# A change to a kernel

A Trainium2 kernel in raw Bass. Each change is traced through the code before it is run; then its result is given, and at the end why.

## The inputs

From the reference program:

~~~python
kernel_name = 'mk_gnn_preln_d4_gnn_r32_ca0c15'
~~~

The reference program's inputs, by name, type and shape:

~~~text
x: float32 [3125, 256]
src: int32 [53125]
dst: int32 [53125]
edge_attr_64: float32 [53125, 64]
L0_gnn_Wp1: float32 [256, 256]
L0_gnn_bp1: float32 [256]
L0_gnn_Wm1: float32 [256, 512]
L0_gnn_bm1: float32 [256]
L0_gnn_Wm2: float32 [256, 512]
L0_gnn_bm2: float32 [256]
L0_gnn_Wm3: float32 [256, 512]
L0_gnn_bm3: float32 [256]
L0_gnn_ln2_g: float32 [256]
L0_gnn_ln2_b: float32 [256]
L0_gnn_ln3_g: float32 [256]
L0_gnn_ln3_b: float32 [256]
L1_gnn_W_dis: float32 [16, 256]
L2_gnn_W1: float32 [256, 256]
L2_gnn_b1: float32 [256]
L2_gnn_W2: float32 [256, 256]
L2_gnn_b2: float32 [256]
L3_gnn_W1: float32 [320, 256]
L3_gnn_b1: float32 [256]
L3_gnn_W2: float32 [256, 256]
L3_gnn_b2: float32 [256]
L3_gnn_Wg: float32 [320, 256]
L3_gnn_bg: float32 [256]
L3_gnn_gamma: float32 [256]
L3_gnn_beta: float32 [256]
~~~

## The kernel

This version passes the check below. Parts that the changes do not touch are left out, as marked.

~~~python
import concourse.bass as bass
from concourse import mybir
from contextlib import ExitStack
N_NODES, N_EDGES, D, D_EDGE, D_Q = 3125, 53125, 256, 64, 16
P = 128
TILES = (N_NODES + P - 1) // P
ROWS = TILES * P
STEPS = 416
EDGES = P * STEPS
G = 4
GROUPS = STEPS // G
PAIRS = STEPS // 2
FIRST_PART = 12
TAB_DMAS = -(-TILES // 4)
OF_SLOT = [7, 6, 6, 6]
RING = 4
Q_FIRST = 2 * RING * G
IDX_RING = 8
BIG = 3.0e38
EPS = 1e-5
W_TAB = [D, D, D, D + D_Q, D, 2 * D]
W_STATE = [D, D, D, D + 2, D, D]
MAX, WSUM, SUM, MLP = "max", "weighted sum", "sum", "gated mlp"
KIND = [MAX, MAX, MAX, WSUM, SUM, MLP]
(M_PROJ, M_A_H, M_A_P, M_B_H, M_B_P, M_C_H, M_C_P, M_Q, M_S_H, M_S_P, M_EDGE) = range(11)
POOLED = (M_A_P, M_B_P, M_C_P, M_S_P)
BY_DVE = POOLED + (M_S_H,)
WGT_AT = {M_PROJ: 0, M_A_H: 2, M_A_P: 4, M_B_H: 6, M_B_P: 8, M_C_H: 10, M_C_P: 12, M_S_H: 14, M_S_P: 16}
BIASES = {M_PROJ: [0], M_A_H: [1], M_B_H: [2], M_C_H: [3], M_S_H: [4, 5], M_EDGE: [6, 7]}
B_CORE = 8
STAGE_W = {M_Q: D_Q, M_EDGE: 2 * D}
def build(nc, dram, out):
    f32, i32, bf16, f32r = mybir.dt.float32, mybir.dt.int32, mybir.dt.bfloat16, mybir.dt.float32r
    ALU, ACT, AX = mybir.AluOpType, mybir.ActivationFunctionType, mybir.AxisListType
    ds = bass.ds
    ctx = ExitStack()
    with ctx:
        def sb(name, shape, dt=f32):
            return ctx.enter_context(nc.sbuf_tensor(name, shape, dt))
        def sem(name):
            return ctx.enter_context(nc.semaphore(name))
        X = sb("X", [P, TILES * D])
        H = sb("H", [P, TILES * D])
        PG_W = STEPS * D_Q
        PG = sb("PG", [P, PG_W])
        RING_W = RING * G * 2 * D
        arena = sb("arena", [P, RING_W + 4272])
        state = sb("state", [P, RING * G, D + 2])
        with nc.sbuf_tensor("wgt_early", [P, 14, D], f32) as wgt_early:
# ... lines 50 to 73 left out
        Q = sb("Q", [P, TILES * D_Q])
# ... lines 75 to 96 left out
        rn = sb("rn", [P, TILES])
        def slots(at, n, w):
            return arena[:, at:at + n * w].rearrange("p (s w) -> p s w", w=w)
        ring_mlp = slots(0, RING * G, 2 * D)
        ring_wide = slots(0, RING * G, D + D_Q)
        ring_one = slots(0, RING * G, D)
        RINGS = {MAX: ring_one, SUM: ring_one, WSUM: ring_wide, MLP: ring_mlp}
        Y = arena[:, RING * G * D:RING * G * D + TILES * D]
        after = RING * G * D + TILES * D
# ... lines 106 to 108 left out
        HOT_W = P + 32
# ... lines 110 to 118 left out
        tp = [ctx.enter_context(nc.psum_tensor(f"tp{i}", [P, 512], f32)) for i in range(2)]
        mm_pair = ctx.enter_context(nc.psum_tensor("mm_pair", [P, 1024], f32))
        mm = [mm_pair[:, 0:512], mm_pair[:, 512:1024]]
        core = [ctx.enter_context(nc.psum_tensor(f"core{i}", [P, 512], f32)) for i in range(2)]
        tailT = ctx.enter_context(nc.psum_tensor("tailT", [P, 512], f32))
        tailU = ctx.enter_context(nc.psum_tensor("tailU", [P, 512], f32))
# ... lines 125 to 144 left out
        tp_ready, at_ready, mm_ready, mm_used = (sem(n) for n in ("tp_ready", "at_ready", "mm_ready", "mm_used"))
# ... lines 146 to 148 left out
        var_ready, sd_ready, norm_ready = sem("var_ready"), sem("sd_ready"), sem("norm_ready")
# ... lines 150 to 155 left out
        h_sum, h_scaled, x_sum = sem("h_sum"), sem("h_scaled"), sem("x_sum")
# ... lines 157 to 170 left out
        hT_hi, hT_lo = (attr_split[:, i, :].rearrange("p (s w) -> p s w", w=2 * P) for i in range(2))
        def weights(at, n=1):
            return wgt_early[:, at:at + n, :] if at < 14 else wgt[:, at - 14:at - 14 + n, :]
        def col(t, k, w, n=None):
            n = w if n is None else n
            return t[:, k * w:k * w + n] if isinstance(k, int) else t[:, ds(k * w, n)]
        def tile_of(t, k):
            return t[:, k:k + 1] if isinstance(k, int) else t[:, ds(k, 1)]
        def wait(eng, s, v):
            if not isinstance(v, int) or v > 0:
                eng.wait_ge(s, v)
        def wait_paced(eng, s, v):
            wait(eng, s, v)
            if not isinstance(v, int):
                eng.sem_inc(pace)
        def tiles(eng, body, peel=1, between=None):
            for k in range(4 * peel):
                body(k, k % 4)
            for first, end in ((peel, FIRST_PART // 4), (FIRST_PART // 4, TILES // 4)) if between else ((peel, TILES // 4),):
                if first == FIRST_PART // 4:
                    between()
                with eng.Fori(first, end) as r:
                    for i in range(4):
                        body(r * 4 + i, i)
            body(TILES - 1, 0)
        def groups(eng, body, unroll, after_first=None):
            for g in range(unroll):
                body(g, g)
            if after_first:
                after_first()
            with eng.Fori(1, GROUPS // unroll) as r:
                for i in range(unroll):
                    body(r * unroll + i, i)
        def consumer(m):
            return (mm_used if m in BY_DVE else out_act), TILES * sum((i in BY_DVE) == (m in BY_DVE) for i in range(m))
        Q_BASE, EDGE_BASE = consumer(M_Q)[1], consumer(M_EDGE)[1]
        def earlier(g, slot, h, lag):
            d = (h - lag) // 2
            return g * 2 + (h - lag), g + d, (slot + d) % RING, (h - lag) % 2
        def used_rows(ps, g):
            return (msg_done, g * (G // 2)) if KIND[ps] == MLP else (state_done, ps * STEPS + g * G)
        def state_rows(ps):
            t = dram["states_wide"] if W_STATE[ps] > D else dram["states"]
            return t
        @block.sync
        def _(sp):
            for c in range(5):
                sp.dma_start(X[:, :].rearrange("p (k w) -> p k w", w=D)[:, 5 * c:5 * c + 5, :],
                             dram["x"].rearrange("(k p) w -> p k w", p=P)[:, 5 * c:5 * c + 5, :]).then_inc(x_in[c], 16)
            sp.dma_start(dst_prev[:, :], dram["dst"]).then_inc(dst_in, 16)
            for row in (0, D_EDGE):
                sp.dma_start(raw_wattr[row:row + D_EDGE, :, :], dram["w_attr"]).then_inc(small_in, 16)
            sp.dma_start(weights(0, 2), dram["w_proj"]).then_inc(small_in, 16)
            for at, name in ((2, "w_l0a"), (6, "w_l0b"), (10, "w_l0c"), (14, "w_sage")):
                sp.dma_start(weights(at, 4), dram[name]).then_inc(w_in, 16)
            for t, name in ((wq[:, :, :], "w_q"), (wedge[:, :, :], "w_edge")):
                sp.dma_start(t, dram[name]).then_inc(w_in, 16)
# ... lines 228 to 232 left out
            for i in range(2 * D_Q):
                half = STEPS // 2
                sp.dma_start(dram["q_edge"][0:EDGES, :].rearrange("(p t) w -> p (t w)", t=STEPS)[:, i * half:(i + 1) * half],
                             zeros[:, 0:half]).then_inc(zero_out, 16)
            def table(ps, src, s, first):
                for k in range(0, TILES, 4):
                    n = min(4, TILES - k)
                    wait(sp, s, first + k + n)
                    sp.dma_start(dram[f"table{ps}"][k * P:(k + n) * P, 0:D].rearrange("(k p) w -> p k w", p=P),
                                 src[:, k * D:(k + n) * D].rearrange("p (k w) -> p k w", w=D)).then_inc(tab_out[ps], 16)
            idx_per = GROUPS // IDX_RING
            def load_idx(g, slot):
                piece = dram["src"][g] if isinstance(g, int) else dram["src"][ds(g, 1)].rearrange("a p k -> (a p) k")
                sp.dma_start(idx[:, slot * G:slot * G + G], piece).then_inc(idx_in[slot], 16)
            def first_indices():
                for g in range(IDX_RING):
                    load_idx(g, g)
# ... lines 250 to 252 left out
                def dump(g, slot):
                    wait(sp, state_done, ps * STEPS + g * G + G)
                    piece = rows[:, g * G * w:(g + 1) * G * w] if isinstance(g, int) else rows[:, ds(g * (G * w), G * w)]
                    sp.dma_start(piece.rearrange("p (t w) -> p t w", w=w),
                                 state[:, slot * G:slot * G + G, 0:w]).then_inc(dumped[slot], 16)
                def load_attr(g, slot):
                    piece = dram["attr"][g] if isinstance(g, int) else dram["attr"][ds(g, 1)].rearrange("a p k -> (a p) k")
                    for row in (0, D_EDGE):
                        sp.dma_start(attr_raw[row:row + D_EDGE, slot, :], piece).then_inc(attr_in[slot], 16)
# ... lines 262 to 265 left out
                def body(g, slot):
                    if lag and not (isinstance(g, int) and g + 2 > GROUPS):
                        wait(sp, attr_done, g + 1)
                        load_attr(g + 2, slot % 2)
                    if not isinstance(g, int) or g >= lag:
                        dump(g - lag, (slot - lag) % RING)
                        if not isinstance(g, int) or g - lag + IDX_RING < GROUPS:
                            wait(sp, *used_rows(ps, g - lag + 1))
                            load_idx(g - lag + IDX_RING, (slot - lag) % IDX_RING)
# ... lines 275 to 311 left out
            def edge_table(k, slot):
                wait(sp, out_act, EDGE_BASE + k + 1)
                rows = dram["table5"][k * P:(k + 1) * P, :] if isinstance(k, int) else dram["table5"][ds(k * P, P), :]
                sp.dma_start(rows, ring_mlp[:, slot, :]).then_inc(tab5_out[slot], 16)
# ... lines 316 to 357 left out
                def attr_low(g, slot):
                    wait_paced(pool, attr_hi, g + 1)
                    low = attr_split[0:D_EDGE, slot % 2, :]
                    pool.tensor_tensor(low, attr_raw[0:D_EDGE, slot % 2, :], low.bitcast(f32), ALU.subtract).then_inc(attr_done, 1)
                def body(g, slot):
                    base = (ps * per + 1) * 16
                    wait_paced(pool, idx_in[slot], base if isinstance(g, int) else (g // IDX_RING) * 16 + base)
                    if not (isinstance(g, int) and g < RING):
                        wait_paced(pool, *used_rows(ps, g - (RING - 1)))
                    rs = slot % RING
                    for i in range(G):
                        pool.indirect_dma_start(RINGS[KIND[ps]][:, rs * G + i, 0:w], None, dram[f"table{ps}"],
                                                bass.IndirectOffsetOnAxis(idx[:, slot * G + i:slot * G + i + 1], 0)
                                                ).then_inc(rows_in[rs], 16)
                    if ps == 5:
                        attr_low(g, slot)
# ... lines 374 to 410 left out
                    def add_beta(k, slot):
                        wait_paced(pool, h_norm, 5 * TILES + k + 1)
                        x = col(X, k, D)
                        pool.tensor_tensor(x, x, lnw[:, 5, :], ALU.add).then_inc(beta_added, 1)
# ... lines 415 to 418 left out
        def _(pe):
            def stage(m, ready):
                w, base = STAGE_W.get(m, D), m * TILES
                used, used_base = consumer(m)
                src = PG if m in POOLED else H
                def transposes(k, slot):
                    ready(k, slot)
                    wait(pe, at_ready, base + max(k - 1, 0))
                    if m == M_EDGE:
                        wait(pe, at_low, k - 1)
                    for c in range(2):
                        last = nc.tensor.transpose(tp[slot % 2][:, c * P:(c + 1) * P],
                                                   src[:, k * D + c * P:k * D + c * P + P], ident[:, :])
                    last.then_inc(tp_ready, 1)
                def multiply(k, slot):
                    wait(pe, at_ready, base + k + 1)
                    if k == 0 and m > 0:
                        before, before_base = consumer(m - 1)
                        wait(pe, before, before_base + TILES)
                    wait(pe, used, used_base + max(k - 1, 0))
                    o = mm[slot % 2][:, 0:w]
                    rows = BIASES.get(m, [])
                    if m == M_EDGE:
                        wait(pe, at_low, k + 1)
                        for n, (left, right) in enumerate(((hT_hi, wedge_hi), (hT_hi, wedge_lo), (hT_lo, wedge_hi))):
                            for c in range(2):
                                nc.tensor.matmul(o, left[:, slot % 2, c * P:(c + 1) * P], right[:, c, :],
                                                 start=(n == c == 0), stop=False)
                        last = nc.tensor.matmul(o, bias_rows[:, :], bias[:, rows[0] * D:(rows[-1] + 1) * D], start=False, stop=True)
                    else:
                        for c in range(2):
                            rhs = wq[:, c, :] if m == M_Q else weights(WGT_AT[m] + c)[:, 0, :]
                            last = nc.tensor.matmul(o, aT[:, slot % 2, c, :], rhs, start=(c == 0), stop=(c == 1 and not rows))
                        for n, b in enumerate(rows):
                            last = nc.tensor.matmul(o, bias_rows[:, :], bias[:, b * D:(b + 1) * D], start=False,
                                                    stop=(n == len(rows) - 1))
                    last.then_inc(mm_ready, 1)
                for k in range(TILES):
                    transposes(k, k % 4)
                    if k:
                        multiply(k - 1, (k - 1) % 4)
                multiply(TILES - 1, 0)
            def nothing(k, slot):
                pass
            def pooled(ps):
                def ready(k, slot):
                    n = OF_SLOT[slot]
                    wait(pe, pooled_in[slot], (k // 4) * 16 + 16 * (ps * n + 1))
                return ready
# ... lines 468 to 470 left out
                def body(g, slot):
                    wait(pe, hot_done, g * G + G)
                    for i in range(G):
                        row = hot[:, slot * G + i, :]
                        last = nc.tensor.matmul(o, row[:, 0:P], row[:, P:P + TILES], start=False, stop=False)
                    last.then_inc(hot_used, 1)
# ... lines 477 to 500 left out
                def attr_part(u, g, slot, h):
                    if h == 0:
                        wait(pe, attr_done, g + 1)
                    wait(pe, z_done, u)
                    for i in range(2):
                        rows = attr_split[:, slot % 2, (2 * h + i) * P:(2 * h + i + 1) * P]
                        nc.tensor.matmul(mm[i], rows, wattr_hi[:, :], start=True, stop=False)
                        last = nc.tensor.matmul(mm[i], rows, wattr_lo[:, :], start=False, stop=True)
                    last.then_inc(z_ready, 1)
                def hidden_T(u, slot, h):
                    wait(pe, z_done, u + 1)
                    wait(pe, hT_done, u - 1)
                    wait(pe, hid_low, u - 1)
                    for i in range(2):
                        for c in range(2):
                            last = nc.tensor.transpose(tp[h][:, (2 * i + c) * P:(2 * i + c + 1) * P],
                                                       ring_mlp[:, slot * G + 2 * h + i, c * P:(c + 1) * P], ident[:, :])
                    last.then_inc(hT_ready, 1)
                def core_part(u, slot, h):
                    wait(pe, hid_low, u + 1)
                    wait(pe, msg_done, u - 1)
                    for i in range(2):
                        o = core[h][:, i * D:(i + 1) * D]
                        for n, (left, right) in enumerate(((hid_hi, w2_hi), (hid_hi, w2_lo), (hid_lo, w2_hi))):
                            for c in range(2):
                                nc.tensor.matmul(o, left[:, h, (2 * i + c) * P:(2 * i + c + 1) * P], right[:, c, :],
                                                 start=(n == c == 0), stop=False)
                        last = nc.tensor.matmul(o, bias_rows[:, :], bias[:, B_CORE * D:(B_CORE + 1) * D], start=False, stop=True)
                    last.then_inc(core_ready, 1)
                def body(g, slot):
                    for h in range(2):
                        attr_part(g * 2 + h, g, slot, h)
                        for lag, part in ((1, hidden_T), (2, core_part)):
                            u, _, s, hh = earlier(g, slot, h, lag)
                            if not isinstance(u, int) or u >= 0:
                                part(u, s, hh)
# ... lines 537 to 543 left out
            pe.wait_ge(small_in, 16 * 3)
            stage(M_PROJ, lambda k, slot: wait(pe, h_norm, k + 1))
            pe.wait_ge(w_in, 16 * 12)
            stage(M_A_H, nothing)
            counts()
            tail(0)
            stage(M_A_P, pooled(0))
            stage(M_B_H, lambda k, slot: wait(pe, relu_done, k + 1))
            tail(1)
            stage(M_B_P, pooled(1))
            stage(M_C_H, lambda k, slot: wait(pe, out_dve, k + 1))
            tail(2)
            stage(M_C_P, pooled(2))
            stage(M_Q, lambda k, slot: wait(pe, h_norm, 3 * TILES + k + 1))
            tail(3)
            stage(M_S_H, lambda k, slot: wait(pe, h_norm, 4 * TILES + k + 1))
            tail(4)
            stage(M_S_P, pooled(4))
            pe.wait_ge(wedge_set, 2)
            stage(M_EDGE, lambda k, slot: wait(pe, h_norm, 5 * TILES + k + 1))
            pe.wait_ge(wattr_set, 2)
            edge_mlp()
            tail(5)
        @block.scalar
        def _(act):
            def normalised(func, src, dst, k):
                nc.scalar.activation(col(dst, k, D), col(src, k, D), func, bias=tile_of(nmr, k),
                                     scale=tile_of(rstd, k)).then_inc(h_norm, 1)
            def stage(m, output, norm=None, between=None):
                base = m * TILES
                def copy_T(k, slot):
                    wait(act, tp_ready, base + k + 1)
                    if isinstance(k, int):
                        wait(act, mm_ready, base + max(k - 1, 0))
                    else:
                        wait(act, mm_ready, base + k - 1)
                    to = hT_hi[:, slot % 2, :] if m == M_EDGE else aT[:, slot % 2, :, :].rearrange("p c n -> p (c n)")
                    nc.scalar.activation(to, tp[slot % 2][:, 0:2 * P], ACT.Copy).then_inc(at_ready, 1)
                lag = 2 if norm else 0
                if norm:
                    act.wait_ge(norm_ready, norm[0])
                def body(k, slot):
                    if norm and not (isinstance(k, int) and k >= TILES):
                        normalised(norm[1], norm[2], H, k)
                    if not isinstance(k, int) or k >= lag:
                        copy_T(k - lag, (slot - lag) % 4)
                    if output and (not isinstance(k, int) or k > lag):
                        output(k - lag - 1, (slot - lag - 1) % 4)
                tiles(act, body, between=between)
                for k in range(TILES, TILES + lag):
                    body(k, k % 4)
                if output:
                    output(TILES - 1, 0)
            def root(n, first=0, end=TILES):
                act.wait_ge(var_ready, n)
                nc.scalar.activation(sd[:, first:end], mv[:, 1, first:end], ACT.Sqrt,
                                     bias=eps_t[:, 0:1]).then_inc(sd_ready, 1)
            def normalise(n, func, src, dst):
                act.wait_ge(norm_ready, n)
                tiles(act, lambda k, slot: normalised(func, src, dst, k))
            def product_to(m, dst, func):
                def output(k, slot):
                    wait(act, mm_ready, m * TILES + k + 1)
                    nc.scalar.activation(col(dst, k, D), mm[slot % 2][:, 0:D], func).then_inc(out_act, 1)
                return output
            def relu_y(k, slot):
                wait(act, mm_used, consumer(M_A_P)[1] + k + 1)
                nc.scalar.activation(col(H, k, D), col(Y, k, D), ACT.Relu).then_inc(relu_done, 1)
            def weigh_rows():
                def body(g, slot):
                    wait(act, dot_done, g + 1)
                    wait(act, state_done, 3 * STEPS + (g - (RING - 1)) * G if not isinstance(g, int) else (3 * STEPS + (g - (RING - 1)) * G if g >= RING else 0))
                    for i in range(G):
                        s = slot * G + i
                        last = nc.scalar.activation(weighted[:, s, 0:D], ring_wide[:, s, 0:D], ACT.Copy,
                                                    scale=weighted[:, s, D:D + 1])
                        last.then_inc(wrow_done, 1)
                groups(act, body, RING)
            def edge_gates():
                def attr_high(g, slot):
                    wait(act, attr_in[slot % 2], (g - slot % 2) * 16 + 32)
                    wait(act, z_ready, g * 2 - 2)
                    nc.scalar.activation(attr_split[:, slot % 2, :], attr_raw[:, slot % 2, :], ACT.Copy).then_inc(attr_hi, 1)
                def gate(u, slot, h):
                    wait(act, z_done, u + 1)
                    z = ring_mlp[:, slot * G + 2 * h:slot * G + 2 * h + 2, D:2 * D]
                    nc.scalar.activation(z, z, ACT.Sigmoid).then_inc(sig_done, 1)
                def hidden(u, slot, h):
                    wait(act, hT_ready, u + 1)
                    wait(act, core_ready, u - 1)
                    nc.scalar.activation(hid_hi[:, h, :], tp[h][:, :], ACT.Relu).then_inc(hT_done, 1)
                attr_high(0, 0)
                def body(g, slot):
                    for h in range(2):
                        u, _, s, hh = earlier(g, slot, h, 1)
                        if not isinstance(u, int) or u >= 0:
                            gate(u, s, hh)
                            hidden(u, s, hh)
                        if h == 0:
                            attr_high(g + 1, slot + 1)
                groups(act, body, RING)
                gate(PAIRS - 1, RING - 1, 1)
                hidden(PAIRS - 1, RING - 1, 1)
            for row in (0, 32):
                act.dma_start(raw_bias[row:row + 1, :, :], dram["bias"]).then_inc(bias_in, 16)
            act.wait_ge(consts, 14)
            for row in (0, 32):
                nc.scalar.activation(bias_rows[row:row + 1, :], ones_sq[row:row + 1, :], ACT.Copy).then_inc(bias_set, 1)
            act.wait_ge(bias_in, 16 * 2)
            for row in (32, 0):
                nc.scalar.activation(bias[row:row + 1, :].rearrange("p (b w) -> p b w", w=D), raw_bias[row:row + 1, :, :],
                                     ACT.Copy).then_inc(bias_hi, 1)
            def second_part():
                root(2, FIRST_PART, TILES)
                act.wait_ge(norm_ready, 2)
            root(1, 0, FIRST_PART)
            stage(M_PROJ, product_to(M_PROJ, PG, ACT.Relu), (1, ACT.Relu, X), second_part)
            stage(M_A_H, product_to(M_A_H, Y, ACT.Copy))
            stage(M_A_P, relu_y)
            stage(M_B_H, product_to(M_B_H, Y, ACT.Copy))
            stage(M_B_P, None)
            root(3)
            normalise(3, ACT.Identity, H, H)
            stage(M_C_H, product_to(M_C_H, Y, ACT.Copy))
            stage(M_C_P, None)
            root(4)
            normalise(4, ACT.Identity, H, H)
            root(5)
            def scaled_q(k, slot):
                wait(act, mm_ready, M_Q * TILES + k + 1)
                nc.scalar.activation(col(Q, k, D_Q), mm[slot % 2][:, 0:D_Q], ACT.Copy, scale=0.25).then_inc(out_act, 1)
            stage(M_Q, scaled_q, (5, ACT.Relu, X))
            weigh_rows()
            root(6)
            normalise(6, ACT.Relu, X, H)
            stage(M_S_H, None)
            stage(M_S_P, None)
            root(7)
            def staged(k, slot):
                wait(act, mm_ready, M_EDGE * TILES + k + 1)
                if not (isinstance(k, int) and k < 4):
                    wait(act, tab5_out[slot], (k // 4) * 16)
                nc.scalar.activation(ring_mlp[:, slot, :], mm[slot % 2][:, :], ACT.Copy).then_inc(out_act, 1)
            stage(M_EDGE, staged, (7, ACT.Relu, X))
            edge_gates()
            root(8)
            normalise(8, ACT.Identity, H, H)
        @block.vector
        def _(dve):
            v = nc.vector
            steps = [0]
            def prep(ins):
                steps[0] += 1
                ins.then_inc(prep_step, 1)
                dve.wait_ge(prep_step, steps[0])
            at = {"base": 0, "n": 0}
            def chained(ins, wait=wait):
                at["n"] += 1
                ins.then_inc(node_step, 1)
                wait(dve, node_step, at["base"] + at["n"])
            def chained_once(ins):
                chained(ins)
                at["base"], at["n"] = at["base"] + 1, 0
            def moments(src, w, k):
                v.bn_stats(col(stat, k, 6), col(src, k, w, D)).then_inc(stats_done, 1)
            def pipeline(*parts):
                def body(k, slot, first=0):
                    for j, (part, done, base) in enumerate(parts):
                        if j < first or (isinstance(k, int) and k < j):
                            continue
                        if j:
                            wait(dve, parts[j - 1][1], parts[j - 1][2] + k - j + 1)
                        part(k - j, (slot - j) % 4).then_inc(done, 1)
                tiles(dve, body, peel=1 if len(parts) < 5 else 2)
                for j in range(1, len(parts)):
                    body(TILES - 1 + j, j % 4, first=j)
            def moments_of(src, w):
                return (lambda k, slot: v.bn_stats(col(stat, k, 6), col(src, k, w, D))), stats_done, 0
            norms, measured = [0], [0]
            def invert(first=0, end=TILES):
                norms[0] += 1
                measured[0] += end - first
                dve.wait_ge(stats_done, measured[0])
                s3 = stat[:, first * 6:end * 6].rearrange("p (k c) -> p k c", c=6)
                total, var = mv[:, 0, first:end], mv[:, 1, first:end]
                root, scale, shift = sd[:, first:end], rstd[:, first:end], nmr[:, first:end]
                mean_e, dev_e, mean_o, dev_o = (s3[:, :, c] for c in (1, 2, 4, 5))
                v.tensor_tensor(total, mean_e, mean_o, ALU.add).then_inc(node_step, 1)
                v.tensor_tensor(var, dev_e, dev_o, ALU.add).then_inc(node_step, 1)
                at["base"] += 2
                chained_once(v.tensor_tensor(root, mean_e, mean_o, ALU.subtract))
                chained_once(v.tensor_tensor(root, root, root, ALU.mult))
                chained_once(v.tensor_scalar(root, root, 0.25, None, ALU.mult))
                chained_once(v.scalar_tensor_tensor(out=var, in0=var, scalar=1.0 / D, in1=root,
                                                    op0=ALU.mult, op1=ALU.add))
                v.engine_nop().then_inc(var_ready, 1)
                dve.wait_ge(sd_ready, norms[0])
                chained_once(v.reciprocal(scale, root))
                v.scalar_tensor_tensor(out=shift, in0=total, scalar=-0.5, in1=scale,
                                       op0=ALU.mult, op1=ALU.mult).then_inc(norm_ready, 1)
                dve.wait_ge(norm_ready, norms[0])
            for k in range(TILES):
                if k % 5 == 0:
# ... lines 747 to 785 left out
            v.tensor_scalar(chain_sum[:, :], ident[:, :], tmp[:, 1, 0:1], None, ALU.mult).then_inc(chain_rhs, 1)
            def scan_step(ps, t, slot, t_mask, src):
                w = W_STATE[ps]
                if isinstance(t, int) and t == 0:
                    v.tensor_copy(state[:, slot, 0:w], src).then_inc(state_done, 1)
                    return
                wait(dve, state_done, ps * STEPS + t)
                mask, op0, op1 = (keep_max, ALU.add, ALU.max) if KIND[ps] == MAX else (keep_sum, ALU.mult, ALU.add)
                v.scalar_tensor_tensor(out=state[:, slot, 0:w], in0=state[:, (slot - 1) % (RING * G), 0:w],
                                       scalar=tile_of(mask, t_mask), in1=src, op0=op0, op1=op1).then_inc(state_done, 1)
            def slot_free(ps, g, slot):
                wait(dve, dumped[slot], (ps * (GROUPS // RING) + g // RING) * 16)
            def rows_there(ps, g, slot):
                wait(dve, rows_in[slot], (ps * (GROUPS // RING) + g // RING + 1) * (16 * G))
            def scan_pass(ps, beside=None):
                w = W_STATE[ps]
                def body(g, slot):
                    if ps == 0:
                        wait(dve, hot_used, g - (RING - 1) if not isinstance(g, int) else max(g - (RING - 1), 0))
                        for i in range(G):
                            row = hot[:, slot * G + i, :]
                            v.tensor_scalar(row[:, 0:P], iota_lo[:, :], tile_of(dst_lo, g * G + i), None, ALU.is_equal)
                            v.tensor_scalar(row[:, P:P + TILES], iota_hi[:, :], tile_of(dst_hi, g * G + i), None,
                                            ALU.is_equal).then_inc(hot_done, 1)
                    rows_there(ps, g, slot)
                    slot_free(ps, g, slot)
                    for i in range(G):
                        scan_step(ps, g * G + i, slot * G + i, g * G + i, RINGS[KIND[ps]][:, slot * G + i, 0:w])
# ... lines 814 to 816 left out
                def both(g, slot):
                    body(g, slot)
                    beside(g, slot)
# ... lines 820 to 842 left out
                def scans(g, slot):
                    slot_free(ps, g, slot)
                    for i in range(G):
                        wait(dve, wrow_done, g * G + i + 1)
                        scan_step(ps, g * G + i, slot * G + i, g * G + i, weighted[:, slot * G + i, :])
                def body(g, slot):
                    dots(g, slot)
                    if not (isinstance(g, int) and g == 0):
                        scans(g - 1, (slot - 1) % RING)
                groups(dve, body, RING, after_first)
                scans(GROUPS - 1, RING - 1)
            def mlp_pass():
                ps = 5
                dve.wait_ge(out_act, EDGE_BASE + TILES)
                def add(u, g, slot, h):
                    if h == 0:
                        rows_there(ps, g, slot)
                    wait(dve, z_ready, u + 1)
                    z = ring_mlp[:, slot * G + 2 * h:slot * G + 2 * h + 2, :]
                    v.tensor_tensor(z, mm_pair[:, :].rearrange("p (s w) -> p s w", w=2 * D), z, ALU.add).then_inc(z_done, 1)
                def low(u, g, slot, h):
                    wait(dve, hT_done, u + 1)
                    v.scalar_tensor_tensor(out=hid_lo[:, h, :], in0=tp[h][:, :], scalar=0.0, in1=hid_hi[:, h, :].bitcast(f32),
                                           op0=ALU.max, op1=ALU.subtract).then_inc(hid_low, 1)
                def message(u, g, slot, h):
                    s = slot * G + 2 * h
                    wait(dve, core_ready, u + 1)
                    wait(dve, sig_done, u + 1)
                    v.tensor_tensor(msg[:, h, :].rearrange("p (s w) -> p s w", w=D), core[h][:, :].rearrange("p (s w) -> p s w", w=D),
                                    ring_mlp[:, s:s + 2, D:2 * D], ALU.mult).then_inc(msg_done, 1)
                def scan(u, g, slot, h, i):
                    if h == 0 and i == 0:
                        slot_free(ps, g, slot)
                    if i == 0:
                        wait(dve, msg_done, u + 1)
                    scan_step(ps, u * 2 + i, slot * G + 2 * h + i, u * 2 + i, msg[:, h, i * D:(i + 1) * D])
                def turn(g, slot, h, first=0, last=4):
                    back = {lag: earlier(g, slot, h, lag) for lag in (1, 2, 3, 4)}
                    exists = {lag: (not isinstance(b[0], int) or b[0] >= 0) and first <= lag <= last
# ... lines 882 to 892 left out
                def body(g, slot):
                    for h in range(2):
                        turn(g, slot, h)
# ... lines 896 to 922 left out
            def pooled(ps, k, slot):
                n = OF_SLOT[slot]
                wait(dve, pooled_in[slot], (k // 4) * 16 + 16 * (ps * n + 1))
            def product(m, k):
                wait(dve, mm_ready, m * TILES + k + 1)
# ... lines 928 to 957 left out
            def sum_halves(m):
                def add(k, slot):
                    product(m, k)
                    return v.tensor_tensor(col(Y, k, D), mm[slot % 2][:, 0:D], col(Y, k, D), ALU.add)
                return add, mm_used, consumer(m)[1]
            def relu_and_add(k, slot):
                return v.scalar_tensor_tensor(out=col(H, k, D), in0=col(Y, k, D), scalar=0.0, in1=col(H, k, D),
                                              op0=ALU.max, op1=ALU.add)
            def first(k, slot):
                product(M_A_P, k)
                y = col(Y, k, D)
                v.tensor_tensor(y, mm[slot % 2][:, 0:D], y, ALU.add).then_inc(mm_used, 1)
            tiles(dve, first)
            scan_pass(1)
            tail(1)
            dve.wait_ge(w_in, 16 * 12)
            pipeline(sum_halves(M_B_P), (relu_and_add, h_sum, 0), moments_of(H, D))
            invert()
            def times_weight(row, n):
                def mult(k, slot):
                    wait(dve, h_norm, n * TILES + k + 1)
                    return v.tensor_tensor(col(H, k, D), col(H, k, D), lnw[:, row, :], ALU.mult)
                return mult
            def plus_shift(k, slot):
                return v.tensor_tensor(col(H, k, D), col(H, k, D), lnw[:, 1, :], ALU.add)
            pipeline((times_weight(0, 1), h_scaled, 0), (plus_shift, out_dve, 0))
            def shift_x(k, slot):
                return v.tensor_tensor(col(X, k, D), col(X, k, D), lnw[:, 3, :], ALU.add)
            pipeline((shift_x, x_sum, 0))
            scan_pass(2)
            tail(2)
            pipeline(sum_halves(M_C_P), (relu_and_add, h_sum, TILES), moments_of(H, D))
            invert()
            def x_plus_h(k, slot):
                return v.tensor_tensor(col(X, k, D), col(X, k, D), col(H, k, D), ALU.add)
            pipeline((times_weight(2, 2), h_scaled, TILES), (x_plus_h, x_sum, TILES), moments_of(X, D))
            invert()
            qe = PG[:, 0:STEPS * D_Q].rearrange("p (t w) -> p t w", w=D_Q)
            def spread(first, end):
                for c in range(D_Q):
                    v.tensor_tensor_scan(qe[:, first:end, c], keep_sum[:, first:end], qe[:, first:end, c], 0.0,
                                         ALU.mult, ALU.add).then_inc(qedge_scan, 1)
            def spread_rest():
                dve.wait_ge(qedge_in[1], 16 * 4)
                spread(Q_FIRST - 1, STEPS)
                dve.wait_ge(qedge_scan, 2 * D_Q)
# ... lines 1004 to 1011 left out
            inv, rr = tmp[:, 5, 0:TILES], tmp[:, 6, 0:TILES]
            def sums(g, n, at):
                return col(PG, g, 4 * w, n * w).rearrange("p (k w) -> p k w", w=w)[:, :, at:at + 1]
            def four(t, g, n):
                return col(t, g, 4, n).rearrange("p (k w) -> p k w", w=1)
            def mix(g, n, before):
                old = [(g - 1) * 4 + i for i in range(before)]
                for k in old:
                    wait(dve, mix_inv, g)
                    v.scalar_tensor_tensor(out=col(X, k, D), in0=col(PG, k, w, D), scalar=tile_of(inv, k),
                                           in1=col(X, k, D), op0=ALU.mult, op1=ALU.add).then_inc(mix_pooled, 1)
                if n:
                    for i in range(n):
                        pooled(3, g * 4 + i, i)
                    v.scalar_tensor_tensor(out=four(inv, g, n), in0=sums(g, n, D), scalar=0.01, in1=sums(g, n, D + 1),
                                           op0=ALU.add, op1=ALU.add).then_inc(mix_total, 1)
                if n:
                    wait(dve, mix_total, g + 1)
                    if not isinstance(g, int):
                        dve.sem_inc(pace)
                    v.reciprocal(four(inv, g, n), four(inv, g, n)).then_inc(mix_inv, 1)
                for k in old:
                    wait(dve, mix_pooled, k + 1)
                    wait(dve, mix_share, g)
                    v.scalar_tensor_tensor(out=col(X, k, D), in0=col(H, k, D), scalar=tile_of(rr, k),
                                           in1=col(X, k, D), op0=ALU.mult, op1=ALU.add).then_inc(x_sum, 1)
                if n:
                    wait(dve, mix_inv, g + 1)
                    v.tensor_tensor(four(rr, g, n), sums(g, n, D + 1), four(inv, g, n), ALU.mult).then_inc(mix_share, 1)
                for k in old:
                    wait(dve, x_sum, 2 * TILES + k + 1)
                    moments(X, D, k)
            mix(0, 4, 0)
            with dve.Fori(1, TILES // 4) as g:
                mix(g, 4, 4)
            mix(TILES // 4, 1, 4)
            mix(TILES // 4 + 1, 0, 1)
            invert()
            def own_half(k, slot):
                product(M_S_H, k)
                wait(dve, h_norm, 4 * TILES + k + 1)
                v.tensor_tensor(col(X, k, D), mm[slot % 2][:, 0:D], col(X, k, D), ALU.add).then_inc(mm_used, 1)
            scan_pass(4, own_half)
            tail(4)
            v.tensor_copy(wedge_hi, wedge[:, :, :]).then_inc(wedge_set, 1)
            dve.wait_ge(wedge_set, 1)
            v.tensor_tensor(wedge_lo, wedge[:, :, :], wedge_hi.bitcast(f32), ALU.subtract).then_inc(wedge_set, 1)
            dve.wait_ge(w2_in, 16)
            v.tensor_copy(w2_hi, w2[:, :, :]).then_inc(wedge_set, 1)
            dve.wait_ge(wedge_set, 3)
            v.tensor_tensor(w2_lo, w2[:, :, :], w2_hi.bitcast(f32), ALU.subtract).then_inc(wedge_set, 1)
            def sage(k, slot):
                product(M_S_P, k)
                return v.scalar_tensor_tensor(out=col(X, k, D), in0=mm[slot % 2][:, 0:D], scalar=tile_of(icnt, k),
                                              in1=col(X, k, D), op0=ALU.mult, op1=ALU.add)
            pipeline((sage, mm_used, consumer(M_S_P)[1]), moments_of(X, D))
            invert()
            def low_part(k, slot):
                wait(dve, at_ready, M_EDGE * TILES + k + 1)
                wait(dve, mm_ready, M_EDGE * TILES + k - 1)
                v.tensor_tensor(hT_lo[:, slot % 2, :], tp[slot % 2][:, 0:2 * P], hT_hi[:, slot % 2, :].bitcast(f32),
                                ALU.subtract).then_inc(at_low, 1)
            tiles(dve, low_part)
            mlp_pass()
            tail(5)
            def last_sum(k, slot):
                pooled(5, k, slot)
                return v.tensor_tensor(col(H, k, D), col(PG, k, D), col(H, k, D), ALU.add)
            pipeline((last_sum, h_sum, 2 * TILES), moments_of(H, D))
            invert()
            dve.wait_ge(beta_added, TILES)
            pipeline((times_weight(4, 6), h_scaled, 2 * TILES), (x_plus_h, out_dve, TILES))
def kernel(x, src, dst, edge_attr_64, **w):
    import numpy as np
    import concourse.bacc as bacc
    from concourse.bass_utils import run_bass_kernel_spmd
    def pad(a, n, value=0):
        a = np.asarray(a)
        return np.concatenate([a, np.full((n - a.shape[0],) + a.shape[1:], value, a.dtype)])
    def weights(*parts):
        a = np.concatenate([np.asarray(p) for p in parts], 0)
        return a.reshape(-1, P, a.shape[1]).transpose(1, 0, 2)
    w = {k: np.asarray(v) for k, v in w.items()}
# ... lines 1095 to 1115 left out
    dram = {n: nc.dram_tensor(f"in_{n}", a.shape, mybir.dt.from_np(a.dtype), kind="ExternalInput").ap()
# ... lines 1117 to 1120 left out
    for n, shape in scratch.items():
        dram[n] = nc.dram_tensor(n, shape, mybir.dt.float32, kind="Internal").ap()
    out = nc.dram_tensor("out", (N_NODES, D), mybir.dt.float32, kind="ExternalOutput").ap()
# ... lines 1124 to 1127 left out
~~~

## The check

Each version is built for the chip and then run in the instruction-level simulator with its race detector on. The run must end, and the outputs must be finite and agree with the reference within bounds. A version can fail by a data race, a semaphore race, a deadlock, NaN or inf, wrong values, a read of memory that it has not written, or a refusal by the build. The simulator fills memory that was never written with NaN and refuses most reads of bytes that still belong to an earlier tile.

## Change 1, to the kernel above

~~~diff
--- before.py
+++ after.py
@@ -11,6 +11,7 @@
 GROUPS = STEPS // G
 PAIRS = STEPS // 2
 FIRST_PART = 12
+MEASURED = FIRST_PART + 4
 TAB_DMAS = -(-TILES // 4)
 OF_SLOT = [7, 6, 6, 6]
 RING = 4
@@ -183,11 +184,11 @@
             wait(eng, s, v)
             if not isinstance(v, int):
                 eng.sem_inc(pace)
-        def tiles(eng, body, peel=1, between=None):
+        def tiles(eng, body, peel=1, between=None, at=None):
             for k in range(4 * peel):
                 body(k, k % 4)
-            for first, end in ((peel, FIRST_PART // 4), (FIRST_PART // 4, TILES // 4)) if between else ((peel, TILES // 4),):
-                if first == FIRST_PART // 4:
+            for first, end in ((peel, at // 4), (at // 4, TILES // 4)) if between else ((peel, TILES // 4),):
+                if between and first == at // 4:
                     between()
                 with eng.Fori(first, end) as r:
                     for i in range(4):
@@ -569,7 +570,7 @@
             def normalised(func, src, dst, k):
                 nc.scalar.activation(col(dst, k, D), col(src, k, D), func, bias=tile_of(nmr, k),
                                      scale=tile_of(rstd, k)).then_inc(h_norm, 1)
-            def stage(m, output, norm=None, between=None):
+            def stage(m, output, norm=None, between=None, at=FIRST_PART):
                 base = m * TILES
                 def copy_T(k, slot):
                     wait(act, tp_ready, base + k + 1)
@@ -589,7 +590,7 @@
                         copy_T(k - lag, (slot - lag) % 4)
                     if output and (not isinstance(k, int) or k > lag):
                         output(k - lag - 1, (slot - lag - 1) % 4)
-                tiles(act, body, between=between)
+                tiles(act, body, between=between, at=at)
                 for k in range(TILES, TILES + lag):
                     body(k, k % 4)
                 if output:
@@ -598,9 +599,9 @@
                 act.wait_ge(var_ready, n)
                 nc.scalar.activation(sd[:, first:end], mv[:, 1, first:end], ACT.Sqrt,
                                      bias=eps_t[:, 0:1]).then_inc(sd_ready, 1)
-            def normalise(n, func, src, dst):
+            def normalise(n, func, src, dst, between=None):
                 act.wait_ge(norm_ready, n)
-                tiles(act, lambda k, slot: normalised(func, src, dst, k))
+                tiles(act, lambda k, slot: normalised(func, src, dst, k), between=between, at=FIRST_PART)
             def product_to(m, dst, func):
                 def output(k, slot):
                     wait(act, mm_ready, m * TILES + k + 1)
@@ -653,11 +654,13 @@
             for row in (32, 0):
                 nc.scalar.activation(bias[row:row + 1, :].rearrange("p (b w) -> p b w", w=D), raw_bias[row:row + 1, :, :],
                                      ACT.Copy).then_inc(bias_hi, 1)
-            def second_part():
-                root(2, FIRST_PART, TILES)
-                act.wait_ge(norm_ready, 2)
+            def second_part(n):
+                def roots():
+                    root(n, FIRST_PART, TILES)
+                    act.wait_ge(norm_ready, n)
+                return roots
             root(1, 0, FIRST_PART)
-            stage(M_PROJ, product_to(M_PROJ, PG, ACT.Relu), (1, ACT.Relu, X), second_part)
+            stage(M_PROJ, product_to(M_PROJ, PG, ACT.Relu), (1, ACT.Relu, X), second_part(2))
             stage(M_A_H, product_to(M_A_H, Y, ACT.Copy))
             stage(M_A_P, relu_y)
             stage(M_B_H, product_to(M_B_H, Y, ACT.Copy))
@@ -668,26 +671,25 @@
             stage(M_C_P, None)
             root(4)
             normalise(4, ACT.Identity, H, H)
-            root(5)
+            root(5, 0, FIRST_PART)
             def scaled_q(k, slot):
                 wait(act, mm_ready, M_Q * TILES + k + 1)
                 nc.scalar.activation(col(Q, k, D_Q), mm[slot % 2][:, 0:D_Q], ACT.Copy, scale=0.25).then_inc(out_act, 1)
-            stage(M_Q, scaled_q, (5, ACT.Relu, X))
+            stage(M_Q, scaled_q, (5, ACT.Relu, X), second_part(6))
             weigh_rows()
-            root(6)
-            normalise(6, ACT.Relu, X, H)
+            root(7, 0, FIRST_PART)
+            normalise(7, ACT.Relu, X, H, second_part(8))
             stage(M_S_H, None)
-            stage(M_S_P, None)
-            root(7)
+            stage(M_S_P, None, between=lambda: root(9, 0, FIRST_PART), at=MEASURED)
             def staged(k, slot):
                 wait(act, mm_ready, M_EDGE * TILES + k + 1)
                 if not (isinstance(k, int) and k < 4):
                     wait(act, tab5_out[slot], (k // 4) * 16)
                 nc.scalar.activation(ring_mlp[:, slot, :], mm[slot % 2][:, :], ACT.Copy).then_inc(out_act, 1)
-            stage(M_EDGE, staged, (7, ACT.Relu, X))
+            stage(M_EDGE, staged, (9, ACT.Relu, X), second_part(10))
             edge_gates()
-            root(8)
-            normalise(8, ACT.Identity, H, H)
+            root(11)
+            normalise(11, ACT.Identity, H, H)
         @block.vector
         def _(dve):
             v = nc.vector
@@ -706,7 +708,7 @@
                 at["base"], at["n"] = at["base"] + 1, 0
             def moments(src, w, k):
                 v.bn_stats(col(stat, k, 6), col(src, k, w, D)).then_inc(stats_done, 1)
-            def pipeline(*parts):
+            def pipeline(*parts, between=None):
                 def body(k, slot, first=0):
                     for j, (part, done, base) in enumerate(parts):
                         if j < first or (isinstance(k, int) and k < j):
@@ -714,7 +716,7 @@
                         if j:
                             wait(dve, parts[j - 1][1], parts[j - 1][2] + k - j + 1)
                         part(k - j, (slot - j) % 4).then_inc(done, 1)
-                tiles(dve, body, peel=1 if len(parts) < 5 else 2)
+                tiles(dve, body, between=between, at=MEASURED)
                 for j in range(1, len(parts)):
                     body(TILES - 1 + j, j % 4, first=j)
             def moments_of(src, w):
@@ -990,8 +992,9 @@
             invert()
             def x_plus_h(k, slot):
                 return v.tensor_tensor(col(X, k, D), col(X, k, D), col(H, k, D), ALU.add)
-            pipeline((times_weight(2, 2), h_scaled, TILES), (x_plus_h, x_sum, TILES), moments_of(X, D))
-            invert()
+            pipeline((times_weight(2, 2), h_scaled, TILES), (x_plus_h, x_sum, TILES), moments_of(X, D),
+                     between=lambda: invert(0, FIRST_PART))
+            invert(FIRST_PART, TILES)
             qe = PG[:, 0:STEPS * D_Q].rearrange("p (t w) -> p t w", w=D_Q)
             def spread(first, end):
                 for c in range(D_Q):
@@ -1042,11 +1045,14 @@
                     wait(dve, x_sum, 2 * TILES + k + 1)
                     moments(X, D, k)
             mix(0, 4, 0)
-            with dve.Fori(1, TILES // 4) as g:
+            with dve.Fori(1, MEASURED // 4) as g:
+                mix(g, 4, 4)
+            invert(0, FIRST_PART)
+            with dve.Fori(MEASURED // 4, TILES // 4) as g:
                 mix(g, 4, 4)
             mix(TILES // 4, 1, 4)
             mix(TILES // 4 + 1, 0, 1)
-            invert()
+            invert(FIRST_PART, TILES)
             def own_half(k, slot):
                 product(M_S_H, k)
                 wait(dve, h_norm, 4 * TILES + k + 1)
@@ -1064,8 +1070,8 @@
                 product(M_S_P, k)
                 return v.scalar_tensor_tensor(out=col(X, k, D), in0=mm[slot % 2][:, 0:D], scalar=tile_of(icnt, k),
                                               in1=col(X, k, D), op0=ALU.mult, op1=ALU.add)
-            pipeline((sage, mm_used, consumer(M_S_P)[1]), moments_of(X, D))
-            invert()
+            pipeline((sage, mm_used, consumer(M_S_P)[1]), moments_of(X, D), between=lambda: invert(0, FIRST_PART))
+            invert(FIRST_PART, TILES)
             def low_part(k, slot):
                 wait(dve, at_ready, M_EDGE * TILES + k + 1)
                 wait(dve, mm_ready, M_EDGE * TILES + k - 1)
~~~

### Trace

1. The diff, hunk by hunk.
 - `MEASURED = FIRST_PART + 4` is 16.
 - `tiles` gains `at`, the tile index where `between` runs.
 - `stage` gains `at=FIRST_PART` and `normalise` gains `between`; both pass them to `tiles`.
 - `second_part(n)` becomes a factory for `root(n, 12, 25)` plus a wait on `norm_ready` n. It touches `sd`, `mv`, `var_ready`, `sd_ready`.
 - ACT roots are renumbered: M_Q takes 5/6, M_S_H 7/8, M_EDGE 9/10, the last norm 11. `root(9, 0, 12)` sits inside `stage(M_S_P)` at tile 16.
 - `pipeline` gains `between` at 16 and loses `peel=2` for five or more parts.
 - DVE `invert()` splits into (0,12) and (12,25) for the x_plus_h pipeline, for `mix` and for the `sage` pipeline. These touch `stat`, `mv`, `sd`, `rstd`, `nmr`, `node_step`, `stats_done`.

2. Loop ranges. With `between`, `at=16` gives Fori(1,4) and Fori(4,6), i.e. tiles 4..15 and 16..23, with tile 24 last. `at=12` gives (1,3) and (3,6). Without `between`, the conditional expression never evaluates `at // 4`, and `if between and ...` short-circuits, so `at=None` is harmless. With `peel=1`, the smallest symbolic k is 4; a five-part pipeline has j at most 4, so k-j is at least 0. The dropped peel does no harm even for a pipeline in left-out lines.

3. Numbering of norms. DVE `norms` counts: 1, 2 (first norm, split as `root(1..)`/`second_part(2)` expect), 3 (B), 4 (C), 5 and 6 (X after C), 7 and 8 (mix), 9 and 10 (sage), 11 (last). ACT uses the same 1..11. The `h_norm` bases (0..6 times 25) are unchanged, since each norm still normalises 25 tiles.

4. Are the first twelve statistics there at each early invert?
 - x_plus_h pipeline, three parts: after body(15), moments exist for 0..13, so 14 of the 12 needed.
 - sage, two parts: moments 0..14.
 - mix: after g=3, `old` was 8..11, so exactly 12 statistics.
 `dve.wait_ge(stats_done, measured[0])` is therefore met in all three. `invert` stands outside the Fori bodies, so its static `node_step` values are each used once.

5. X after C. DVE at tile 16 stops in `dve.wait_ge(sd_ready, 5)`. ACT is in `normalise(4, ...)`, which needs only `norm_ready` 4 and runs 25 tiles, then `root(5, 0, FIRST_PART)` raises sd_ready to 5. ACT then normalises X tiles 0..11 into H.
 Could that overwrite H while DVE still reads it? moments for tile 13 waited for `x_sum` at TILES+14, so x_plus_h on tiles 0..13 has completed before norm_ready 5 rises. The remaining DVE work touches tiles 14 and above. Column ranges of `stat`, `sd`, `rstd` and `nmr` are disjoint.

6. M_Q at tile 12: `root(6, 12, 25)` waits var_ready 6. Before it ACT did copy_T(0..9) and scaled_q(0..8), whose `mm_ready` comes from PE multiplies of M_Q. Those need `at_ready`, `out_act` and the end of M_C_P (already passed by DVE), and nothing further from DVE. DVE finishes the pipeline with h_norm already at 75 or more, reaches invert(12,25), and var_ready 6 arrives. No cycle.

7. mix. ACT `root(7, 0, 12)` follows `weigh_rows`; DVE waits sd_ready 7 after g=3. Then ACT overwrites H 0..11. The mix reads of H for those tiles are closed by `wait(dve, x_sum, 2 * TILES + k + 1)` before their moments. Later mix trips read H from 12 on. `root(8)` precedes ACT's `stage(M_S_H)`, and the remaining mix trips wait on `pooled_in` and their own counters, with `pooled` printed as a DMA wait. No ACT product is needed in between. The bodies of `tail` and the pool side are partly left out; the printed waits show no cycle.

8. sage and `root(9)` inside M_S_P. DVE must get sage(0..15) done before its invert. sage(15) needs multiply(15), which PE issues after transposes(16). That transpose needs `at_ready` base+15; multiply(15) needs at_ready base+16 and 14 uses. ACT has issued copy_T(0..15) before `root(9)`, so all are met. ACT then gives sd_ready 9, DVE raises norm_ready 9, and both continue with tiles 16..24. ACT's remaining copies free PE's multiplies, and DVE's sage(16..24) free the mm banks. This place closes.

9. M_EDGE with `second_part(10)`. Question: does anything ACT does before tile 12 need DVE work that stands after invert(12,25)?
 ACT order: body(0), body(1) normalise; body(2) normalises and does copy_T(0); body(3) normalises tile 3, does copy_T(1), and then, since `k > lag`, calls `output(0)`, i.e. `staged(0)`. That waits `wait(act, mm_ready, M_EDGE * TILES + k + 1)`, the first M_EDGE product.

10. PE side. In `stage(M_EDGE)`, multiply(0) waits at_ready (met by copy_T(0)), mm_used for all of M_S_P (met once DVE has done sage(24)), and then, under `if m == M_EDGE:`, `wait(pe, at_low, k + 1)`, i.e. at_low 1. Only after that does it reach `last.then_inc(mm_ready, 1)`.

11. DVE side. at_low is raised by `low_part`, through `tiles(dve, low_part)`, which is written after `invert(FIRST_PART, TILES)`. That invert is norm 10: it raises var_ready to 10 and stops at `dve.wait_ge(sd_ready, norms[0])` with value 10. low_part(0) cannot be issued until the wait is met.

12. The tenth sd_ready comes only from ACT's `root(10, 12, 25)`, called from `between` when first == 3, after body(0..11). ACT is held in body(3). The circle is:
 - ACT staged(0) waits for PE multiply(0).
 - PE multiply(0) waits for DVE low_part(0).
 - DVE waits in invert for sd_ready 10.
 - ACT root(10) stands behind staged(0).
 Could low_part(0) pass the invert? The wait is on DVE's own stream, which the Trainium skill gives as in-order, so no. Could sd_ready already be 10? Each `root` raises it by one, and root(1) to root(9) give 9.

13. Why the old order did not do this: `root(7)` preceded the whole M_EDGE stage, so DVE went through its only invert to low_part while ACT was entering the stage. Moving the second half into the middle of the stage makes ACT need low_part before DVE may reach it.

14. The rest: `root(11)` and `normalise(11)` agree with the last unsplit `invert()`, but are never reached.

15. Weighing. Steps 2 to 8 close, with no unordered access found in the printed lines before M_EDGE. The cycle of steps 9 to 12 holds on every schedule, because each wait sits in one engine's own instruction order. The forecast is a deadlock at the start of the M_EDGE stage: ACT in staged(0), PE on at_low 1, DVE on sd_ready 10.

Verdict before the run: it deadlocks (chance of passing: 2 in 100).

### Result

The version deadlocked.

~~~text
DeadlockException: Deadlock detected!
simulate(): machine quiescent with 22 timeline(s) still parked — deadlock:
  core 0 I-1386: parked on SemWait { wait: SyncWait { sync_type: semaphore, id: 157, ant_name: Some("out_act"), wait_mode: sem_ge_imm, wait_value: Some(126), wait_reg: None }, receive_overhead_ns: 0 }
  core 0 I-14154: parked on SemWait { wait: SyncWait { sync_type: semaphore, id: 162, ant_name: Some("sd_ready"), wait_mode: sem_ge_imm, wait_value: Some(10), wait_reg: None }, receive_overhead_ns: 7 }
  core 0 I-4208: parked on SemWait { wait: SyncWait { sync_type: semaphore, id: 164, ant_name: Some("h_norm"), wait_mode: sem_ge_reg, wait_value: None, wait_reg: Some("Pool_tmp_4205") }, receive_overhead_ns: 8 }
  core 0 I-7003: parked on SemWait { wait: SyncWait { sync_type: semaphore, id: 175, ant_name: Some("at_low"), wait_mode: sem_ge_imm, wait_value: Some(1), wait_reg: None }, receive_overhead_ns: 29 }
[cut]
~~~

## Trying a fix

Steps 9 to 12 found this: `sd_ready` 10 is norm 10's `invert`, `at_low` 1 is `multiply(0)`, and `out_act` 126 is `edge_table(0)`. `low_part` 0 to 8 must precede that `invert`; `low_part(10)` must follow, because `copy_T(10)` comes after `root(10)`.

~~~diff
--- before.py
+++ after.py
@@ -1072,5 +1072,4 @@
                                               in1=col(X, k, D), op0=ALU.mult, op1=ALU.add)
             pipeline((sage, mm_used, consumer(M_S_P)[1]), moments_of(X, D), between=lambda: invert(0, FIRST_PART))
-            invert(FIRST_PART, TILES)
             def low_part(k, slot):
                 wait(dve, at_ready, M_EDGE * TILES + k + 1)
@@ -1078,5 +1077,8 @@
                 v.tensor_tensor(hT_lo[:, slot % 2, :], tp[slot % 2][:, 0:2 * P], hT_hi[:, slot % 2, :].bitcast(f32),
                                 ALU.subtract).then_inc(at_low, 1)
-            tiles(dve, low_part)
+            for k in range(TILES):
+                if k == FIRST_PART - 3:
+                    invert(FIRST_PART, TILES)
+                low_part(k, k % 4)
             mlp_pass()
             tail(5)
~~~

Before `root(10)`, ACT issues `copy_T(0..9)` and `staged(0..8)`. DVE now supplies `low_part(0..8)` first, so product 8 completes and ACT reaches the root; DVE's `invert` then meets it. Norm numbers and `stats_done` totals stay the same. The loop is unrolled, which lets 9 fall between multiples of four. The remaining risk is a hidden race or build limit in the MLP pass and last norm, which the failed run never reached. Chance of passing: 86 in 100.

The patched version passed the check.

The run confirms that no wait is left unmet through the last norm; the patched version was not run on a chip. This is a cure: `low_part(0)` to `low_part(8)` now precede the second half's `invert`, and all the splits stay. It gives up the rolled DVE loop and holds that `invert` behind nine low parts. The constant 3 fits this stage's lag of 2. That `staged(4)` to `staged(8)` get their `tab5_out` counts rests on the calls of `edge_table`, which stand in left-out lines, and on the run. M_Q needs no mending, as `scaled_q` needs no `low_part`.

## Why change 1 failed

The deciding rule comes from the code: each engine meets its own waits in written order, so a wait written ahead of work that its own fulfilment needs can never be met.

These are real semaphore waits, so a chip would hang too (not run); the Trainium skill names unsatisfiable waits as a cause of hangs.

The trace in hindsight. The forecast was right, and by the real cause; steps 9 to 12 decided it.

The patched version, which passed, keeps the splits at norms 5 to 10, with `root(9)` inside M_S_P. Step 7 leaned partly on left-out `tail` and pool lines.

To carry over. When a producer's step is split and its second half moves into a consumer's pipelined stage, check whether that stage's own earlier steps need work that another engine can issue only after the second half.
